# A change to a kernel

A Trainium2 kernel in raw Bass. Each change is traced through the code before it is run; then its result is given, and at the end why.

## The inputs

From the reference program:

~~~python
kernel_name = 'mk_early_fusion_d2_tok_img1024_r4_dbd7f9'
~~~

The reference program's inputs, by name, type and shape:

~~~text
x: float32 [16, 96, 96, 3]
txt: float32 [16, 77, 256]
L0_tok_W_proj: float32 [256, 768]
L0_tok_b_proj: float32 [256]
L0_tok_pos_emb: float32 [36, 256]
L0_attn_qkv_w: float32 [256, 768]
L0_attn_qkv_b: float32 [768]
L0_attn_out_w: float32 [256, 256]
L0_attn_out_b: float32 [256]
L0_ffn_up: float32 [8, 512, 256]
L0_ffn_gate: float32 [8, 512, 256]
L0_ffn_down: float32 [8, 256, 512]
L0_ffn_router: float32 [8, 256]
L0_ffn_w_up_s: float32 [512, 256]
L0_ffn_w_gate_s: float32 [512, 256]
L0_ffn_w_down_s: float32 [256, 512]
L1_attn_in_proj_w: float32 [512, 256]
L1_attn_in_proj_b: float32 [512]
L1_attn_conv_w: float32 [256, 1, 4]
L1_attn_conv_b: float32 [256]
L1_attn_x_proj_w: float32 [96, 256]
L1_attn_x_proj_b: float32 [96]
L1_attn_dt_proj_w: float32 [256, 64]
L1_attn_dt_proj_b: float32 [256]
L1_attn_A_log: float32 [1, 16]
L1_attn_D_param: float32 [256]
L1_attn_out_proj_w: float32 [256, 256]
L1_attn_out_proj_b: float32 [256]
L1_attn_skip_proj_w: float32 [256, 256]
L1_attn_skip_proj_b: float32 [256]
L1_ffn_clip_x: float32 [1]
L1_ffn_clip_down: float32 [1]
L1_ffn_w_gate: float32 [704, 256]
L1_ffn_w_up: float32 [704, 256]
L1_ffn_w_down: float32 [256, 704]
~~~

## The kernel

This version passes the check below. Parts that the changes do not touch are left out, as marked.

~~~python
from contextlib import ExitStack
import numpy as np
import concourse.bass as bass
from concourse import mybir
F32 = mybir.dt.float32
BF16 = mybir.dt.bfloat16
I32 = mybir.dt.int32
ALU = mybir.AluOpType
ACT = mybir.ActivationFunctionType
AX = mybir.AxisListType
P = 128
B, IMG, TXT, D = 16, 36, 77, 256
S = IMG + TXT
SROWS = S // 16 * 16
ATTN_LOADS = 9
T = B * S
KT = D // P
PATCH = 768
PK = PATCH // P
HEADS, HD = 16, 16
QUADS = HEADS // 4
HT8 = P // HD
EXPERTS, HID = 8, 512
HT = HID // P
EPS = 1e-5
LN_OPS, LN_VAR = 11, 7
CHOICE_OPS = 6
WORK = 9472
NEG = -1e30
UP, GATE, DOWN, EW = 0, KT * HID, 2 * KT * HID, 2 * KT * HID + HT * D
STATES, TAPS, RANK = 16, 4, 64
GB = 2
GROUPS = B // GB
N = GB * S
CHUNKS = STATES // 2
FFN, FT, FP = 704, 6, 128
FLAST = FFN - (FT - 1) * FP
QMAX = 127.0
ROUND = 1.5 * 2.0 ** 23
S4 = S + S % 2
AT_CONV, AT_SILU, AT_RANK, AT_RANK_OUT, AT_DT, AT_SOFTPLUS, AT_STEPS = 0, 1, 2, 3, 4, 4, 5
AT_GATE, AT_OUT, AT_RESID = 1, 1, 2
AT_NORMALISE, AT_TURN, AT_IN, AT_PAD = 4, 5, 6, 7
OPENING = 1
AT_SKIP = (3, 4)
FIRST_SEQS, OTHER_SEQS = slice(0, GB), slice(GB, B)
BUT_ONE_SEQS, ONE_SEQ = slice(0, B - 1), slice(B - 1, B)
ROUTER_BANKS = (0, 1, 3, 4)
TAIL_SEQS = 4
# ... lines 50 to 55 stand in the diff
C_ID, C_MQ, C_UP = 0, 128, 128 + S
C_REP = C_UP + S
C_E8 = C_REP + 32
C_K128 = C_E8 + EXPERTS
NK128 = (T + ETILE - 1) // ETILE
C_TILE = C_K128 + NK128
C_RES = C_TILE + ETILES
C_RES8 = C_RES + EXPERTS * B
C_TOKEN = C_RES8 + EXPERTS
C_NOBODY = C_TOKEN + B
NCONST = C_NOBODY + 1
class Seq:
    def __init__(self, eng, sem, base=0):
        self.eng, self.sem, self.base, self.n = eng, sem, base, 0
    def done(self, instruction):
        instruction.then_inc(self.sem, 1)
        self.n += 1
    def wait(self):
        self.eng.wait_ge(self.sem, self.base + self.n)
    def step(self, instruction):
        self.done(instruction)
        self.wait()
def build(nc, a, out):
    ctx = ExitStack()
    with ctx:
        def sb(name, shape, dt=F32):
            return ctx.enter_context(nc.sbuf_tensor(name, shape, dt))
        def sem(name):
            return ctx.enter_context(nc.semaphore(name))
        ps = ctx.enter_context(nc.psum_tensor("ps", [P, 8, 512], F32))
# ... lines 86 to 92 stand in the diff
        round_at = sb("round_at", [P, 2])
        stats = sb("stats", [S, B, 6])
        lnt = sb("lnt", [S, 6, B])
        mean = sb("mean", [S, B])
        rstd = sb("rstd", [S, B])
        shift = sb("shift", [S, B])
        arena = sb("arena", [P, EXPERTS * EW])
        work = sb("work", [P, WORK])
        ident = const[:, C_ID:C_ID + P]
        def psb(bank):
            return ps[:, bank, :].bitcast(BF16)
        def decay_ps(n):
            return ps[:, 4 + n, 0:KT * N].rearrange("p (q s) -> p q s", s=S)
        def view(store, at, shape, parts=P):
            n = int(np.prod(shape))
            v = store[0:parts, at:at + n]
            if len(shape) > 1:
                names = "abcd"[:len(shape)]
                v = v.rearrange(f"p ({' '.join(names)}) -> p {' '.join(names)}", **{k: s for k, s in zip(names[1:], shape[1:])})
            return v
        class Place:
            def __init__(self, store, at=0):
                self.store, self.at = store, at
            def take(self, shape, parts=P):
                v = view(self.store, self.at, shape, parts)
                self.at += int(np.prod(shape))
                assert self.at <= self.store.shape[1], self.at
                return v
        pl = Place(arena)
        patches = pl.take((PK, B * IMG))
        tok_w = pl.take((PK, D))
        tok_bias = pl.take((KT,))
        pos = pl.take((KT, IMG))
        tokT = pl.take((KT, B * IMG))
        pl = Place(work)
        qk_w = pl.take((KT, 2 * KT, P))
        qk_b = pl.take((2 * KT,))
        v_w = pl.take((KT, D))
        v_b = pl.take((D,), S)
        o_w = pl.take((KT, D))
        o_b = pl.take((D,), S)
        head_mask = pl.take((2,))
        xn = pl.take((D,), S)
        xT = pl.take((KT, S))
        qkT = pl.take((2 * KT, S))
        negmax = pl.take((HEADS,), S)
        vh = [pl.take((HEADS, 32), S) for _ in range(2)]
        probs = pl.take((QUADS, 4, S), S)
        probsT = pl.take((QUADS, 4, S), S)
        attn = pl.take((QUADS, S))
        rsum = pl.take((HEADS, 1), S)
        attn_n = pl.take((D,), S)
        attn_nT = pl.take((KT, S))
        assert pl.at <= WORK - D - 1
        zero = view(work, WORK - D - 1, (D + 1,))
        sh_w = sb("sh_w", [P, EW])
        xn2_all = sb("xn2", [P, B, D + 1])
        xn2_named = xn2_all[0:S]
        xn2 = xn2_named[:, :, 0:D]
# ... lines 152 to 157 stand in the diff
        rtop = pl.take((B, 1), S)
        rpick = pl.take((B, EXPERTS), S)
        chosen = pl.take((B, EXPERTS), S)
        prefix = pl.take((B, EXPERTS), S)
        total = pl.take((EXPERTS, B), S)
        summed = pl.take((EXPERTS, B), S)
        etiles = pl.take((EXPERTS, NK128), S)
        ecount = pl.take((EXPERTS,), S)
        esum = pl.take((EXPERTS,), S)
        ebase = pl.take((EXPERTS,), S)
        tile_ge = pl.take((ETILES, EXPERTS), S)
        tile_e = pl.take((ETILES,), S)
        slotf = pl.take((B,), S)
        s_gate = pl.take((2, 4 * S))
        raw_d = view(work, pl.at, (KT, FFN))
        s_hT = pl.take((HT, 4 * S))
        chosenb = sb("chosenb", [S, B, EXPERTS], BF16)
        upperb = sb("upperb", [S, S], BF16)
        onesb = sb("onesb", [S, S], BF16)
        slot = sb("slot", [S, B], I32)
        tile_expert = sb("tile_expert", [1, ETILES], I32)
        xg_named = [pl.take((D + 1,)) for _ in range(2)]
        xg = [t[:, 0:D] for t in xg_named]
        xgT = [pl.take((KT, ETILE)) for _ in range(2)]
        e_gate = [pl.take((HID,)) for _ in range(2)]
        e_h = [pl.take((HID,)) for _ in range(2)]
        e_hT = pl.take((HT, ETILE))
        e_y = [pl.take((D,)) for _ in range(2)]
        w_int = [pl.take((D // 2,), FP).bitcast(BF16) for _ in range(2)]
        slot_token = sb("slot_token", [P, ETILES], I32)
        apart = sb("apart", [P, ETILES])
        slots_in = nc.dram_tensor("slots_in", (SLOTS, D + 1), F32).ap()
        answers_e = nc.dram_tensor("answers_e", (T + SLOTS, D), F32).ap()
        pl = Place(sh_w)
        in_w = pl.take((KT, 2 * D))
        in_b = pl.take((2 * KT,))
        conv_w = pl.take((KT, TAPS))
        conv_b = pl.take((KT,))
        rank_w = pl.take((KT, RANK))
        rank_b = pl.take((1,), RANK)
        bc_w = pl.take((KT, 96))
# ... lines 199 to 207 left out
        pl = Place(xT2_flat)
# ... lines 209 to 232 left out
        guq = sb("guq", [P, KT, 2 * FT * FP], BF16)
        gq, uq = guq[:, :, 0:FT * FP], guq[:, :, FT * FP:2 * FT * FP]
        dq = sb("dq", [FP, FT, D], BF16)
        wscale = sb("wscale", [P, 3, FT])
        winv = sb("winv", [P, 2 * FT])
        clips = sb("clips", [P, 2])
        clip_sig = sb("clip_sig", [P, 2])
        raw_gu = xn2_all[0:FP, :, 0:D]
        pl = Place(arena)
        hid = pl.take((FT, T), FP)
# ... lines 243 to 257 left out
        xqT = pl.take((KT * T // 2,)).bitcast(BF16).rearrange("p (k t) -> p k t", k=KT)
        pl4 = Place(work)
        hq = pl4.take((FT * T // 2,), FP).bitcast(BF16).rearrange("p (m t) -> p m t", m=FT)
        const_in, tok_in, txt_in, attn_in = sem("const_in"), sem("tok_in"), sem("txt_in"), sem("attn_in")
        cast_done, pool_set = sem("cast_done"), sem("pool_set")
# ... lines 263 to 266 left out
        score_ps, negmax_ready = sem("score_ps"), sem("negmax_ready")
# ... lines 268 to 285 left out
        xn3_ready, x3T_ps, x3T_ready, xin_ps, res_ps = sem("xn3_ready"), sem("x3T_ps"), sem("x3T_ready"), sem("xin_ps"), sem("res_ps")
        xpad_ready, res_ready, conv_ps, xc_ready = sem("xpad_ready"), sem("res_ready"), sem("conv_ps"), sem("xc_ready")
        proj_ps, proj_ready, dt_ps, softplus_ready = sem("proj_ps"), sem("proj_ready"), sem("dt_ps"), sem("softplus_ready")
        sp_step, bc_step, bc3_ready, delta_ready, dx_ready = (sem("sp_step"), sem("bc_step"), sem("bc3_ready"), sem("delta_ready"),
                                                              sem("dx_ready"))
        b_ps, decay_ready, c_out, c_in = sem("b_ps"), sem("decay_ready"), sem("c_out"), [sem("c_in0"), sem("c_in1")]
        drive_ready, state_ready, read_ready, read_used = sem("drive_ready"), sem("state_ready"), sem("read_ready"), sem("read_used")
        yT_ready, ssm_ps, resid3_ready = sem("yT_ready"), sem("ssm_ps"), sem("resid3_ready")
        pair_ready, decay_zero, shift_ready = sem("pair_ready"), sem("decay_zero"), sem("shift_ready")
        patch_in = [sem(f"patch_in{n}") for n in range(PK // 2)]
        clip_in, ffn_d_in = sem("clip_in"), sem("ffn_d_in")
        ffn_in, wq_step, wq_ready, wqT_ps, wqT_ready = sem("ffn_in"), sem("wq_step"), sem("wq_ready"), sem("wqT_ps"), sem("wqT_ready")
        f_step, xn4_ready, amax_ready, amaxT_ps, scale_ready, scale_ps = (sem("f_step"), sem("xn4_ready"), sem("amax_ready"),
                                                                      sem("amaxT_ps"), sem("scale_ready"), sem("scale_ps"))
        dscale_ready, dscaleT_ps, clip_exp = sem("dscale_ready"), sem("dscaleT_ps"), sem("clip_exp")
        xq_ready, xqT_ps, xqT_ready = sem("xq_ready"), sem("xqT_ps"), sem("xqT_ready")
        fgate_ps, fup_ps, fgate_ready = sem("fgate_ps"), sem("fup_ps"), sem("fgate_ready")
        hid_even, hid_odd, fup_ready = sem("hid_even"), sem("hid_odd"), sem("fup_ready")
        hmax_ready, hq_even, hq_odd, fdown_ps, fy_ready, final_ready = (sem("hmax_ready"), sem("hq_even"), sem("hq_odd"),
                                                                     sem("fdown_ps"), sem("fy_ready"), sem("final_ready"))
        fscale_ready = sem("fscale_ready")
        xmax_ready, xround, xclip, hround, hclip = sem("xmax_ready"), sem("xround"), sem("xclip"), sem("hround"), sem("hclip")
        gathered, resid2_ready = [sem(f"gathered{n}") for n in range(B // 4)], sem("resid2_ready")
        block = ctx.enter_context(nc.Block())
        @block.sync
        def _(sp):
            for part in range(PK // 2):
                k = slice(2 * part, 2 * part + 2)
                sp.dma_start(tok_w[:, k, :], a["tok_w"][:, k, :]).then_inc(patch_in[part], 16)
                sp.dma_start(patches[:, k, :], a["patches"][:, k, :]).then_inc(patch_in[part], 16)
            sp.dma_start(tok_bias, a["tok_b"]).then_inc(tok_in, 16)
            sp.dma_start(pos, a["pos"]).then_inc(tok_in, 16)
            sp.dma_start(const[:, :], a["const"]).then_inc(const_in, 16)
            sp.dma_start(resid[IMG:S, :, :], a["txt"].rearrange("b s d -> s b d")).then_inc(txt_in, 16)
            for dst, name in ((qk_w, "qk_w"), (qk_b, "qk_b"), (v_w, "v_w"), (o_w, "o_w"), (head_mask, "head_mask")):
                sp.dma_start(dst, a[name]).then_inc(attn_in, 16)
            for dst, name in ((v_b, "v_b"), (o_b, "o_b")):
                sp.dma_start(dst[0:SROWS], a[name].broadcast_to([SROWS, D])).then_inc(attn_in, 16)
                sp.dma_start(dst[SROWS:S], a[name]).then_inc(attn_in, 16)
            for c, name in enumerate(("clip_x", "clip_h")):
                sp.dma_start(clips[:, c:c + 1], a[name].broadcast_to([P, 1])).then_inc(clip_in, 16)
# ... lines 327 to 333 stand in the diff
            for e in range(EXPERTS):
                sp.dma_start(arena[:, e * EW:(e + 1) * EW], a["ex_w"][e]).then_inc(experts_in, 16)
            sp.wait_ge(scattered, 16 * B)
            def load_tile(j, par, first):
                if not first:
                    sp.wait_ge(xgT_ps, j - 1)
                    sp.wait_ge(token_kept, 3 * j - 3)
                sp.dma_start(xg_named[par], slots_in[bass.ds(j * ETILE, ETILE), :]).then_inc(xg_in[par], 16)
            load_tile(0, 0, True)
            load_tile(1, 1, True)
            for n, name in enumerate(("f_gate", "f_up")):
                sp.dma_start(raw_gu[:, n * FT:(n + 1) * FT, :], a[name]).then_inc(ffn_in, 16)
            sp.wait_ge(sdown_ps, 8)
            for dst, name in ((in_w, "in_w"), (in_b, "in_b"), (conv_w, "conv_w"), (conv_b, "conv_b"), (rank_w, "rank_w"),
                              (rank_b, "rank_b"), (bc_w, "bc_w"), (bc_b, "bc_b"), (dt_w, "dt_w"), (dt_b, "dt_b"),
                              (d_par, "d_par"), (out_w, "out_w"), (skip_w, "skip_w"), (outskip_b, "outskip_b")):
                sp.dma_start(dst, a[name]).then_inc(ssm_in, 16)
            sp.dma_start(raw_d, a["f_down"]).then_inc(ffn_d_in, 16)
            sp.dma_start(a_neg, a["a_log"].broadcast_to([P, STATES])).then_inc(ssm_in, 16)
            with sp.Fori(0, (ETILES - 2) // 2) as i:
                j = 2 * i
                for par in range(2):
                    load_tile(j + par + 2, par, False)
            sp.wait_ge(wq_ready, 2 * FT)
            for par in range(2):
                sp.wait_ge(ey_out[par], 16 * (ETILES // 2))
            for n in range(B // 4):
                theirs = answers_e[4 * n * S:4 * (n + 1) * S].rearrange("(b s) d -> s b d", s=S)
                for rows in (slice(0, SROWS), slice(SROWS, S)):
                    sp.dma_start(xn2[rows, 4 * n:4 * n + 4, :], theirs[rows]).then_inc(gathered[n], 16)
            for g in range(GROUPS):
                par = g % 2
                sp.wait_ge(proj_ready, 4 * g + 2)
                sp.dma_start(c_rows[par], bc[STATES:2 * STATES, :]).then_inc(c_out, 16)
                sp.wait_ge(c_out, 16 * (g + 1))
                if g >= 2:
                    sp.wait_ge(read_ready, CHUNKS * (g - 1) + 2)
                sp.dma_start(c_all[par], c_rows[par].unsqueeze(0).broadcast_to([P, STATES, N])).then_inc(c_in[par], 16)
            for n in range(B // 2):
                sp.wait_ge(final_ready, 2 * n + 2)
                for rows in (slice(0, SROWS), slice(SROWS, S)):
                    sp.dma_start(out[2 * n:2 * n + 2, rows].rearrange("b s d -> s b d"), resid[rows, 2 * n:2 * n + 2, :]).then_inc(out_done, 16)
            sp.wait_ge(out_done, 16 * B)
        def pool_attention(pool):
            def spread_keys(b):
                pool.wait_ge(qk_ready, b + 1)
                pool.tensor_tensor(kz, qkT[:, KT:2 * KT, :].unsqueeze(2).broadcast_to([P, KT, 2, S]),
                                   head_mask.unsqueeze(1).unsqueeze(3).broadcast_to([P, KT, 2, S]), ALU.mult).then_inc(kz_ready, 1)
# ... lines 382 to 401 left out
        def pool_ssm(pool):
            def split(g, par):
                pool.wait_ge(proj_ready, 4 * g + 4)
                mid, low = slice(32, 64), slice(64, 96)
# ... lines 406 to 410 left out
            def step(g, par, c_loads, more=True):
                for c in range(CHUNKS):
# ... lines 413 to 422 left out
                    pool.tensor_tensor(read[kp], state[kp], c_all[par][:, 2 * c:2 * c + 2, :].unsqueeze(2).broadcast_to([P, 2, KT, N]), ALU.mult)\
# ... lines 424 to 435 left out
        @block.gpsimd
        def _(pool):
# ... lines 438 to 450 left out
            def keep_tokens(j):
                pool.wait_ge(xg_in[j % 2], 16 * (j // 2) + 16)
                named = xg_named[j % 2][:, D:D + 1]
                pool.tensor_scalar(apart[:, j:j + 1], named, float(T), float(P * j), ALU.is_ge, ALU.mult).then_inc(token_kept, 1)
# ... lines 455 to 470 left out
        def act_rstd(act, turn, seqs=slice(0, B), load=True):
# ... lines 472 to 477 left out
        def act_attention(act):
# ... lines 479 to 481 left out
            def exps(b, r):
                act.wait_ge(negmax_ready, QUADS * b + r + 1)
# ... lines 484 to 487 left out
            def turn_probs(b, r):
                act.wait_ge(probsT_ps, QUADS * b + r + 1)
                act.activation(probsT[:, r], ps[0:S, 3 + r, 0:4 * S].rearrange("p (j s) -> p j s", j=4), ACT.Copy).then_inc(turned_act, 1)
            def outputs(b):
                act.wait_ge(av_ps, b + 1)
                act.activation(attn, ps[:, 7, 0:QUADS * S].rearrange("p (r s) -> p r s", r=QUADS), ACT.Copy).then_inc(attn_copied, 1)
# ... lines 494 to 496 left out
            def step(b, back=True, more=True):
# ... lines 498 to 502 left out
                for r in range(1, QUADS):
# ... lines 504 to 571 left out
        def act_weights_down(act):
            for n in range(FT // 2):
                act.wait_ge(wqT_ps, 2 * FT + n + 1)
                for m in range(2 * n, 2 * n + 2):
                    rows = slice(0, FP if m < FT - 1 else FLAST)
                    last = act.activation(dq[rows, m, :], ps[rows, 1 + n, m % 2 * D:(m % 2 + 1) * D], ACT.Copy)
                last.then_inc(wqT_ready, 1)
        def act_ffn(act):
# ... lines 580 to 611 left out
            for piece in range(B // 2):
                if piece + 1 < B // 2:
                    round_hid(piece + 1)
                if piece % 2 == 1:
                    act.wait_ge(hclip, piece + 1)
                    cols = slice(2 * piece * S, (2 * piece + 2) * S)
                    act.activation(hq[:, :, cols], hid[:, :, cols], ACT.Identity, bias=round_at[0:FP, 1:2]).then_inc(hq_odd, 1)
        def act_ssm(act):
# ... lines 620 to 648 left out
            def projections(g, par, first=False):
# ... lines 650 to 653 left out
                for dst, rows in ((bc, 96), (bc_hi, 96), (bc3[par], 32)):
                    act.activation(dst[0:rows, :], ps[0:rows, 0, N:2 * N], ACT.Identity, bias=bc_b[0:rows, :]).then_inc(proj_ready, 1)
# ... lines 656 to 710 left out
            with act.Fori(0, (GROUPS - 4) // 2) as i:
                for half in range(2):
                    step(2 * i + 1 + half, 1 - half)
            step(GROUPS - 3, 1)
            step(GROUPS - 2, 0, turn_next=False)
            step(GROUPS - 1, 1, more=False, turn_next=False)
        @block.scalar
        def _(act):
            act_tokens(act)
            act_rstd(act, 0)
            act.wait_ge(clip_in, 2 * 16)
            act.activation(clip_sig[:, :], clips[:, :], ACT.Exp, scale=-1.0).then_inc(clip_exp, 1)
            act_attention(act)
            act_router(act)
            act_shared(act)
            act_experts(act)
            act_weights_down(act)
            act_rstd(act, 3, FIRST_SEQS)
            act_ssm(act)
            act_rstd(act, 6, LAST_SEQS, load=False)
            act_ffn(act)
        def dve_layernorm(dve, turn, seqs=slice(0, B)):
            q = Seq(dve, dve_ln, LN_OPS * turn)
            me, qe, mo, qo = (stats[:, seqs, k] for k in (1, 2, 4, 5))
            q.done(dve.tensor_tensor(lnt[:, 0, seqs], me, mo, ALU.add))
            q.done(dve.tensor_tensor(lnt[:, 1, seqs], me, mo, ALU.subtract))
            q.done(dve.tensor_tensor(lnt[:, 2, seqs], qe, qo, ALU.add))
            q.wait()
            q.done(dve.tensor_scalar(mean[:, seqs], lnt[:, 0, seqs], 0.5, None, ALU.mult))
            q.done(dve.tensor_scalar(lnt[:, 2, seqs], lnt[:, 2, seqs], 1.0 / D, EPS, ALU.mult, ALU.add))
            q.step(dve.tensor_tensor(lnt[:, 1, seqs], lnt[:, 1, seqs], lnt[:, 1, seqs], ALU.mult))
            q.step(dve.scalar_tensor_tensor(out=lnt[:, 2, seqs], in0=lnt[:, 1, seqs], scalar=0.25, in1=lnt[:, 2, seqs], op0=ALU.mult, op1=ALU.add))
            assert q.n == LN_VAR
            dve.wait_ge(act_ln, 2 * turn + 2)
            y, v, t = lnt[:, 3, seqs], lnt[:, 2, seqs], lnt[:, 4, seqs]
            q.step(dve.tensor_tensor(t, y, y, ALU.mult))
            q.step(dve.tensor_tensor(t, t, v, ALU.mult))
            q.step(dve.tensor_scalar(t, t, -0.5, 1.5, ALU.mult, ALU.add))
            q.step(dve.tensor_tensor(rstd[:, seqs], y, t, ALU.mult))
            assert q.n == LN_OPS
# ... lines 751 to 757 stand in the diff
            for m in range(KT):
# ... lines 759 to 765 stand in the diff
                    h = B // 2 * IMG
                    dve.tensor_tensor(tokT[:, m, c * h:(c + 1) * h].rearrange("p (b n) -> p b n", n=IMG),
                                      ps[:, 2 * m + c, 0:h].rearrange("p (b n) -> p b n", n=IMG),
                                      pos[:, m, :].unsqueeze(1).broadcast_to([P, B // 2, IMG]), ALU.add).then_inc(tokT_ready, 1)
            dve.wait_ge(txt_in, 16)
            for b in range(B):
                dve.wait_ge(img_ready, b // 2 + 1)
                dve.bn_stats(stats[:, b, :], resid[:, b, :]).then_inc(stats_done, 1)
            dve.wait_ge(stats_done, B)
        def dve_attention(dve):
            def normalise(b, first=False):
                if not first:
                    dve.wait_ge(xnT_ps, b)
                dve.tensor_scalar(xn, resid[:, b, :], mean[:, bass.ds(b, 1)], rstd[:, bass.ds(b, 1)], ALU.subtract, ALU.mult).then_inc(xn_ready, 1)
            def queries_keys(b):
                dve.wait_ge(qk_ps, b + 1)
                dve.tensor_tensor(qkT, ps[:, 1, 0:2 * KT * S].rearrange("p (t s) -> p t s", t=2 * KT),
                                  qk_b.unsqueeze(2).broadcast_to([P, 2 * KT, S]), ALU.add).then_inc(qk_ready, 1)
            def values(b, par):
                dve.wait_ge(v_ps, b + 1)
                dve.tensor_tensor(vh[par][:, :, 0:HD], ps[0:S, 0, 0:D].rearrange("p (h e) -> p h e", h=HEADS),
                                  v_b.rearrange("p (h e) -> p h e", h=HEADS), ALU.add).then_inc(v_ready, 1)
            def maxima(b):
                for r in range(QUADS):
                    dve.wait_ge(score_ps, QUADS * b + r + 1)
                    dve.tensor_reduce(negmax[:, 4 * r:4 * r + 4].unsqueeze(2), ps[0:S, 3 + r, 0:4 * S].rearrange("p (j s) -> p j s", j=4),
                                      AX.X, ALU.max, negate=True).then_inc(negmax_ready, 1)
            def turn_probs(b, r):
                dve.wait_ge(probsT_ps, QUADS * b + r + 1)
                dve.tensor_copy(probsT[:, r], ps[0:S, 3 + r, 0:4 * S].rearrange("p (j s) -> p j s", j=4)).then_inc(turned_dve, 1)
            def weigh(b):
                dve.wait_ge(attnT_ps, b + 1)
                heads = ps[0:S, 2, :].rearrange("p (h e) -> p h e", h=HEADS)
                dve.reciprocal(rsum, heads[:, :, HD:HD + 1]).then_inc(rsum_ready, 1)
                dve.wait_ge(rsum_ready, b + 1)
                dve.tensor_tensor(attn_n.rearrange("p (h e) -> p h e", h=HEADS), heads[:, :, 0:HD],
                                  rsum.broadcast_to([S, HEADS, HD]), ALU.mult).then_inc(attn_ready, 1)
            def add_resid(b):
                dve.wait_ge(oproj_ps, b + 1)
                dve.wait_ge(bias_added, b + 1)
# ... lines 806 to 844 left out
        def dve_router(dve):
# ... lines 846 to 852 left out
            q.step(dve.tensor_tensor(rpick, logits, rtop.broadcast_to([S, B, EXPERTS]), ALU.is_equal))
            e8 = const[0:S, C_E8:C_E8 + EXPERTS].unsqueeze(1).broadcast_to([S, B, EXPERTS])
            q.step(dve.tensor_tensor(rpick, rpick, e8, ALU.mult))
            q.step(dve.tensor_reduce(rtop, rpick, AX.X, ALU.min))
            q.step(dve.tensor_tensor(chosen, rtop.broadcast_to([S, B, EXPERTS]), e8, ALU.is_equal))
            assert q.n == CHOICE_OPS
            dve.tensor_copy(chosenb[:, :, :], chosen).then_inc(chosen_ready, 1)
        def dve_slots(dve):
# ... lines 861 to 864 left out
            q.step(dve.tensor_tensor_scan(summed.rearrange("p e b -> p (e b)"), const[0:S, C_RES:C_RES + EXPERTS * B],
                                          total.rearrange("p e b -> p (e b)"), 0.0, ALU.mult, ALU.add))
            q.step(dve.tensor_tensor(etiles, summed[:, :, B - 1:B].broadcast_to([S, EXPERTS, NK128]),
                                     const[0:S, C_K128:C_K128 + NK128].unsqueeze(1).broadcast_to([S, EXPERTS, NK128]), ALU.is_gt))
            q.step(dve.tensor_reduce(ecount, etiles, AX.X, ALU.add))
            q.step(dve.tensor_tensor_scan(esum, const[0:S, C_RES8:C_RES8 + EXPERTS], ecount, 0.0, ALU.mult, ALU.add))
            q.done(dve.tensor_tensor(ebase, esum, ecount, ALU.subtract))
            q.done(dve.tensor_tensor(summed, summed, total, ALU.subtract))
            q.step(dve.tensor_tensor(tile_ge, const[0:S, C_TILE:C_TILE + ETILES].unsqueeze(2).broadcast_to([S, ETILES, EXPERTS]),
                                     esum.unsqueeze(1).broadcast_to([S, ETILES, EXPERTS]), ALU.is_ge))
            q.step(dve.tensor_reduce(tile_e, tile_ge, AX.X, ALU.add))
            q.done(dve.tensor_scalar(tile_expert[:, :], tile_e[0:1, :], float(EXPERTS - 1), None, ALU.min))
            q.step(dve.scalar_tensor_tensor(out=summed, in0=ebase.unsqueeze(2).broadcast_to([S, EXPERTS, B]), scalar=float(ETILE),
# ... lines 878 to 1034 left out
        def dve_ssm_tables(dve):
# ... lines 1036 to 1042 left out
            dve.tensor_copy(pick, const[0:96, C_REP:C_REP + 32].unsqueeze(2).broadcast_to([96, 32, P])).then_inc(pick_done, 1)
        def dve_ssm(dve):
# ... lines 1045 to 1068 left out
            def drives(g, c, par):
# ... lines 1070 to 1073 left out
                dve.tensor_tensor(drive[kp], dx[par].unsqueeze(1).broadcast_to([P, 2, KT, N]),
                                  ps[:, 2 + kp, 0:2 * N].rearrange("p (n s) -> p n s", n=2).unsqueeze(2).broadcast_to([P, 2, KT, N]),
# ... lines 1076 to 1133 left out
        @block.vector
# ... lines 1135 to 1150 left out
                        for k in range(2 * part, 2 * part + 2):
                            last = pe.matmul(ps[:, 2 * m + c, 0:h], tok_w[:, k, m * P:(m + 1) * P], patches[:, k, c * h:(c + 1) * h],
                                             start=k == 0, stop=k == PK - 1)
                        if part == PK // 2 - 1:
                            last.then_inc(tok_ps, 1)
            pe.wait_ge(tokT_ready, 4)
            pe.wait_ge(const_in, 16)
            for pair in range(B // 2):
                bank = 4 + pair % 4
                if pair >= 4:
                    pe.wait_ge(img_ready, pair - 3)
                for r in range(2):
                    for m in range(KT):
                        b = 2 * pair + r
                        last = pe.transpose(ps[0:IMG, bank, r * D + m * P:r * D + (m + 1) * P], tokT[:, m, b * IMG:(b + 1) * IMG], ident)
                last.then_inc(tokback_ps, 1)
        def pe_attention(pe):
            def turn_x(b, after_v=True):
                pe.wait_ge(xn_ready, b + 1)
                if after_v:
                    pe.wait_ge(v_ready, b)
                for k in range(KT):
                    last = pe.transpose(ps[:, 0, k * S:(k + 1) * S], xn[:, k * P:(k + 1) * P], ident[0:S, 0:S])
                last.then_inc(xnT_ps, 1)
            def queries_keys(b):
                pe.wait_ge(xT_ready, b + 1)
                for t in range(2 * KT):
                    for k in range(KT):
                        last = pe.matmul(ps[:, 1, t * S:(t + 1) * S], qk_w[:, k, t, :], xT[:, k, :],
                                         start=k == 0, stop=k == KT - 1, skip_group_check=True)
                last.then_inc(qk_ps, 1)
            def values(b):
                for k in range(KT):
                    last = pe.matmul(ps[0:S, 0, 0:D], xT[:, k, :], v_w[:, k, :], start=k == 0, stop=k == KT - 1, skip_group_check=True)
                last.then_inc(v_ps, 1)
            def scores(b, first=False):
                pe.wait_ge(kz_ready, b + 1)
                for t in range(KT):
                    for r in range(QUADS):
                        if t == 0 and not first:
                            pe.wait_ge((turned_dve, turned_act)[r // 2], 2 * (b - 1) + r % 2 + 1)
# ... lines 1192 to 1200 stand in the diff
                    last = pe.transpose(ps[0:S, 3 + r, j * S:(j + 1) * S], probs[:, r, j, :], ident[0:S, 0:S])
                last.then_inc(probsT_ps, 1)
            def weighted(b, par):
                pe.wait_ge(v_ready, b + 1)
                pe.wait_ge(turned_dve, 2 * b + 2)
                pe.wait_ge(turned_act, 2 * b + 2)
                for r in range(QUADS):
                    for j in range(4):
                        c = slice(32 * j, 32 * j + 32)
                        last = pe.matmul(ps[c, 7, r * S:(r + 1) * S], vh[par][:, 4 * r + j, :], probsT[:, r, j, :],
                                         start=True, stop=True, tile_position=(0, 32 * j), skip_group_check=True)
                last.then_inc(av_ps, 1)
            def turn_heads(b, first=False):
                pe.wait_ge(attn_copied, b + 1)
                if not first:
                    pe.wait_ge(resid1_ready, b)
                for r in range(QUADS):
                    last = pe.transpose(ps[0:S, 2, r * P:(r + 1) * P], attn[:, r, :], ident)
                last.then_inc(attnT_ps, 1)
            def turn_back(b):
                pe.wait_ge(attn_ready, b + 1)
                for k in range(KT):
                    last = pe.transpose(ps[:, 2, k * S:(k + 1) * S], attn_n[:, k * P:(k + 1) * P], ident[0:S, 0:S])
                last.then_inc(attn_nT_ps, 1)
            def project(b):
                pe.wait_ge(attn_nT_ready, b + 1)
                for k in range(KT):
                    last = pe.matmul(ps[0:S, 2, 0:D], attn_nT[:, k, :], o_w[:, k, :], start=k == 0, stop=k == KT - 1)
                last.then_inc(oproj_ps, 1)
            def step(b, par, back=True, more=True, first_back=False):
                scores(b, first=not back)
                if back:
                    weighted(b - 1, 1 - par)
                if more:
                    turn_x(b + 1)
                turn_probs(b, 0)
                if more:
                    queries_keys(b + 1)
                turn_probs(b, 1)
                if back:
                    turn_heads(b - 1, first_back)
                turn_probs(b, 2)
                if more:
                    values(b + 1)
                turn_probs(b, 3)
                if back:
# ... lines 1247 to 1253 stand in the diff
            queries_keys(0)
            values(0)
            step(0, 0, back=False)
            step(1, 1, first_back=True)
            with pe.Fori(0, (B - 4) // 2) as i:
                for half in range(2):
                    step(2 * i + 2 + half, half)
            step(B - 2, 0)
            step(B - 1, 1, more=False)
            weighted(B - 1, 1)
            turn_heads(B - 1)
            for b in range(TAIL_SEQS):
                pe_turn2(pe, b)
            turn_back(B - 1)
            pe.wait_ge(moe_in, 32)
            for b in range(TAIL_SEQS):
                pe_score(pe, b)
            project(B - 1)
        def pe_score(pe, b):
            pe.wait_ge(xT2_ready, b + 1)
            for k in range(KT):
                last = pe.matmul(ps[0:S, 7, b * EXPERTS:(b + 1) * EXPERTS], xT2[:, k, b * S:(b + 1) * S], router_w[:, k, :],
                                 start=k == 0, stop=k == KT - 1, skip_group_check=True)
            last.then_inc(logits_ps, 1)
        def pe_turn2(pe, b):
            pe.wait_ge(xn2_ready, b + 1)
            if b >= 4:
                pe.wait_ge(xT2_ready, b - 3)
            for k in range(KT):
                last = pe.transpose(ps[:, ROUTER_BANKS[b % 4], k * S:(k + 1) * S], xn2[:, b, k * P:(k + 1) * P], ident[0:S, 0:S])
            last.then_inc(xn2T_ps, 1)
        def pe_router(pe):
            for b in range(TAIL_SEQS, B):
                if b == B - 1:
                    for earlier in range(TAIL_SEQS, B - 2):
                        pe_score(pe, earlier)
                pe_turn2(pe, b)
            for b in range(B - 2, B):
                pe_score(pe, b)
        def pe_counts(pe):
# ... lines 1294 to 1297 left out
        def pe_shared(pe):
            pe.wait_ge(xT2_ready, B)
            def group(g, between=None):
                for m in range(HT):
# ... lines 1302 to 1305 left out
                    for bank, at, done in ((3 + 2 * par, GATE, sgate_ps), (4 + 2 * par, UP, sup_ps)):
                        for k in range(KT):
                            last = pe.matmul(ps[:, bank, 0:4 * S], sh_w[:, at + k * HID + m * P:at + k * HID + (m + 1) * P],
# ... lines 1309 to 1311 left out
                for pair in range(2):
                    pe.wait_ge(sresid_ready, 2 * g + pair + 1)
                    for r in range(2):
                        for m in range(HT):
                            b = 2 * pair + r
                            last = pe.matmul(ps[0:S, pair, r * D:(r + 1) * D], s_hT[:, m, b * S:(b + 1) * S],
                                             sh_w[:, DOWN + m * D:DOWN + (m + 1) * D], start=m == 0, stop=m == HT - 1,
                                             skip_group_check=True)
# ... lines 1320 to 1331 left out
        def pe_experts(pe):
# ... lines 1333 to 1337 left out
            def gate_up(j, par, j_before=None):
                e = expert(j)
                pe.wait_ge(xgT_ready, j + 1)
                for bank, at, done in ((3 - 2 * par, GATE, egate_ps), (4 - 2 * par, UP, eup_ps)):
                    for k in range(KT):
                        last = pe.matmul(ps[:, bank, :], xgT[par][:, k, :], arena[:, bass.ds(e * EW + at + k * HID, HID)],
                                         start=k == 0, stop=k == KT - 1)
                    last.then_inc(done, 1)
                    if at == GATE and j_before is not None:
# ... lines 1347 to 1382 left out
        def pe_weights(pe, w, par):
            pe.wait_ge(wq_ready, w + 1)
            pe.wait_ge(wqT_ready, w + 2)
            for k in range(KT):
                last = pe.transpose(psb(7)[:, k * FP:(k + 1) * FP], w_int[par][:, k * P:(k + 1) * P], identb[0:FP, 0:FP])
            last.then_inc(wqT_ps, 1)
        def pe_weights_down(pe):
            pe.wait_ge(wq_ready, 2 * FT + 1)
            pe.wait_ge(eh_ready, ETILES)
            for n in range(FT // 2):
                for m in range(2 * n, 2 * n + 2):
                    rows = FP if m < FT - 1 else FLAST
                    for k in range(KT):
                        at = m % 2 * D + k * P
                        last = pe.transpose(ps[0:rows, 1 + n, at:at + P], raw_d[:, k, m * FP:m * FP + rows], ident)
                last.then_inc(wqT_ps, 1)
        def pe_ffn(pe):
            def keep_busy(products):
                for _ in range(products):
                    pe.matmul(ps[:, 4, 0:4 * S], identb[:, :], xqT[:, 0, 0:4 * S], start=True, stop=True)
# ... lines 1403 to 1408 left out
            for g in range(FG):
                pe.wait_ge(xq_ready, g + 1)
                for k in range(KT):
                    if g > 1:
                        pe.wait_ge(xqT_ready, KT * (g - 2) + k + 1)
                    for r in range(4):
                        last = pe.transpose(psb(2 * (g % 2) + k)[:, r * S4:r * S4 + S], xqb[g % 2][:, r, k * P:(k + 1) * P], identb[0:S, 0:S])
# ... lines 1416 to 1431 left out
            for k in range(KT):
                last = pe.matmul(ps[:, 6, k * P:(k + 1) * P], onesf[:, :], diag_d[:, k, :], start=True, stop=True, skip_group_check=True)
            last.then_inc(dscaleT_ps, 1)
            keep_busy(12)
            for b in range(B):
# ... lines 1437 to 1439 left out
                for m in range(FT):
                    rows = slice(0, FP if m < FT - 1 else FLAST)
                    last = pe.matmul(ps[0:S, b % 4, 0:D], hq[rows, m, b * S:(b + 1) * S], dq[rows, m, :], start=m == 0, stop=m == FT - 1)
                last.then_inc(fdown_ps, 1)
        def pe_ssm(pe):
# ... lines 1445 to 1452 left out
            def project_in(g, par, half, first=False):
# ... lines 1454 to 1456 left out
                for m in range(half * KT, half * KT + KT):
                    for k in range(KT):
                        last = pe.matmul(ps[:, 1 - m // KT, m % KT * N:(m % KT + 1) * N], in_w[:, k, m * P:(m + 1) * P], x3T[par][:, k, :],
                                         start=k == 0, stop=k == KT - 1, skip_group_check=True)
                    if m % KT == KT - 1:
                        last.then_inc((xin_ps, res_ps)[m // KT], 1)
            def convolve(g):
                pe.wait_ge(xpad_ready, KT * g + KT)
                for m in range(KT):
                    for t in range(TAPS):
                        last = pe.matmul(ps[:, 1, m * N:(m + 1) * N], conv_diag[:, m, t, :], xpad[:, m, :, t:t + S],
                                         start=t == 0, stop=t == TAPS - 1, skip_group_check=True)
                last.then_inc(conv_ps, 1)
            def project_x(g, par):
                pe.wait_ge(xc_ready, KT * g + KT)
                pe.wait_ge(res_ready, KT * g + KT)
                for w, rows, at in ((rank_w, RANK, 0), (bc_w, 96, N)):
                    for k in range(KT):
                        last = pe.matmul(ps[0:rows, 0, at:at + N], w[:, k, :], xc[par][:, k, :], start=k == 0, stop=k == KT - 1,
                                         skip_group_check=True)
                last.then_inc(proj_ps, 1)
            def project_dt(g):
                pe.wait_ge(proj_ready, 4 * g + 1)
                for m in range(KT):
                    last = pe.matmul(ps[:, 1, m * N:(m + 1) * N], dt_w[:, m * P:(m + 1) * P], rankT, start=True, stop=True, skip_group_check=True)
                last.then_inc(dt_ps, 1)
            def spread(g, c, par):
# ... lines 1484 to 1488 left out
                for n in range(2):
                    last = pe.matmul(ps[:, 2 + kp, n * N:(n + 1) * N], pick[:, 2 * c + n, :], bc3[par], start=True, stop=True, skip_group_check=True)
                last.then_inc(b_ps, 1)
            def reduce(g, c, par):
                k, kp = g * CHUNKS + c, c % 2
                if c == 0:
                    pe.wait_ge(yT_ready, g + 1)
                    for m in range(KT):
                        pe.matmul(ps[:, 6, m * N:(m + 1) * N], d_diag[:, m, :], xc[par][:, m, :], start=m == 0, stop=False,
                                  skip_group_check=True)
                if c < CHUNKS - 1:
                    pe.wait_ge(pair_ready, (CHUNKS - 1) * g + c + 1)
                    pe.matmul(ps[:, 6, 0:KT * N], ident, read[kp][:, 0].rearrange("p k s -> p (k s)"), start=False,
                              stop=False, skip_group_check=True).then_inc(read_used, 1)
                else:
                    pe.wait_ge(read_ready, k + 3)
                    for n in range(2):
                        last = pe.matmul(ps[:, 6, 0:KT * N], ident, read[kp][:, n].rearrange("p k s -> p (k s)"), start=False,
                                         stop=n == 1, skip_group_check=True)
                    last.then_inc(read_used, 1)
            def skip(g, par, r):
                if r == 0:
                    pe.matmul(ps[0:S, 7, 0:GB * D].rearrange("p (b d) -> p b d", b=GB), ones2[:, 0:S],
                              outskip_b.unsqueeze(1).broadcast_to([2, GB, D]), start=True, stop=False, skip_group_check=True)
                for k in range(KT):
                    pe.matmul(ps[0:S, 7, r * D:(r + 1) * D], x3T[par][:, k, r * S:(r + 1) * S], skip_w[:, k, :], start=False,
                              stop=False, skip_group_check=True)
            def project_out(g):
                pe.wait_ge(yT_ready, g + 2)
                for r in range(GB):
                    for k in range(KT):
                        last = pe.matmul(ps[0:S, 7, r * D:(r + 1) * D], yT[:, k, r * S:(r + 1) * S], out_w[:, k, :], start=False,
                                         stop=k == KT - 1, skip_group_check=True)
# ... lines 1522 to 1572 left out
        @block.tensor
# ... lines 1574 to 1582 left out
def _constants():
    c = np.zeros((P, NCONST), np.float32)
    c[:, C_ID:C_ID + P] = np.eye(P)
    q, k = np.arange(S)[:, None], np.arange(S)[None, :]
    c[:S, C_MQ:C_MQ + S] = np.where(k > q, NEG, 0.0)
# ... lines 1588 to 1595 left out
    c[:, C_NOBODY] = T + np.arange(P)
# ... lines 1597 to 1599 left out
def _layout(x, n):
# ... lines 1601 to 1603 left out
    a["tok_w"] = _tiles(n["L0_tok_W_proj"].T)
    a["tok_b"] = n["L0_tok_b_proj"].reshape(KT, P).T
    a["pos"] = _tiles(n["L0_tok_pos_emb"].T)
# ... lines 1607 to 1609 left out
    a["qk_b"] = qkv_b[:2 * D].reshape(2 * KT, P).T
    heads = np.array([8 * (j // 2) + 2 * r + j % 2 for r in range(QUADS) for j in range(4)])
# ... lines 1612 to 1615 left out
    a["router_w"] = _tiles(n["L0_ffn_router"].T)
    def expert(gate, up, down):
        return np.concatenate([_tiles(w.T).reshape(P, -1) for w in (up, gate, down)], axis=1)
# ... lines 1619 to 1622 left out
    a["in_w"], a["in_b"] = _tiles(m["in_proj_w"].T), m["in_proj_b"].reshape(2 * KT, P).T
    a["conv_w"] = m["conv_w"].reshape(KT, P, TAPS).transpose(1, 0, 2)
    a["conv_b"] = m["conv_b"].reshape(KT, P).T
    a["rank_w"], a["rank_b"] = _tiles(m["x_proj_w"][:RANK].T), m["x_proj_b"][:RANK, None]
    a["bc_w"] = _tiles(np.tile(m["x_proj_w"][RANK:], (3, 1)).T)
    a["bc_b"] = np.tile(m["x_proj_b"][RANK:], 3)[:, None]
    a["dt_w"], a["dt_b"] = m["dt_proj_w"].T, m["dt_proj_b"].reshape(KT, P).T
    a["a_log"], a["d_par"] = m["A_log"], m["D_param"].reshape(KT, P).T
    a["out_w"], a["skip_w"] = _tiles(m["out_proj_w"].T), _tiles(m["skip_proj_w"].T)
# ... lines 1632 to 1637 left out
    a["const"] = _constants()
# ... lines 1639 to 1650 left out
~~~

## The check

Each version is built for the chip and then run in the instruction-level simulator with its race detector on. The run must end, and the outputs must be finite and agree with the reference within bounds. A version can fail by a data race, a semaphore race, a deadlock, NaN or inf, wrong values, a read of memory that it has not written, or a refusal by the build. The simulator fills memory that was never written with NaN and refuses most reads of bytes that still belong to an earlier tile.

## Change 1, to the kernel above

~~~diff
--- before.py
+++ after.py
@@ -50,6 +50,7 @@
 FIRST_TURNS = (2, 7)
 EARLY_SEQS, LAST_SEQS = slice(0, B - GB), slice(B - GB, B)
 FG = 4
+CASTS = 3 + 2 * (P // 32) ** 2
 ETILE = 128
 ETILES = (T + EXPERTS * (ETILE - 1)) // ETILE
 SLOTS = ETILES * ETILE
@@ -86,7 +87,6 @@
         resid = sb("resid", [S, B, D])
         const = sb("const", [P, NCONST])
         identb = sb("identb", [P, P], BF16)
-        mask_q = sb("mask_q", [S, S], BF16)
         ones2 = sb("ones2", [2, P])
         ones = ones2[0:1, :]
         onesf = sb("onesf", [P, P])
@@ -152,6 +152,9 @@
         xT2_flat = sb("xT2", [P, KT * T])
         xT2 = xT2_flat[:, :].rearrange("p (k t) -> p k t", k=KT)
         kz = view(xT2_flat, 0, (KT, 2, S))
+        last_rows = KT * T - QUADS * S
+        pick_q = view(xT2_flat, last_rows, (QUADS * S // 2,)).bitcast(BF16).rearrange("p (r s) -> p r s", r=QUADS)
+        mask_q = view(xT2_flat, last_rows + QUADS * S // 2, (QUADS * S // 2,)).bitcast(BF16).rearrange("p (r s) -> p r s", r=QUADS)
         pl = Place(work)
         router_w = sb("router_w", [P, KT, EXPERTS])
         logits = pl.take((B, EXPERTS), S)
@@ -327,7 +330,7 @@
             for dst, name in ((router_w[:, :, :], "router_w"), (sh_w[:, :], "sh_w")):
                 sp.dma_start(dst, a[name]).then_inc(moe_in, 16)
             sp.wait_ge(pool_set, 1)
-            sp.wait_ge(cast_done, 4 + KT + 2)
+            sp.wait_ge(cast_done, CASTS + KT + 2)
             sp.dma_start(slots_in.rearrange("(t p) d -> p t d", p=P),
                          zero.unsqueeze(1).broadcast_to([P, ETILES, D + 1])).then_inc(slots_zeroed, 16)
             sp.wait_ge(tokback_ps, B // 2)
@@ -751,7 +754,11 @@
         def dve_tokens(dve):
             dve.wait_ge(const_in, 16)
             dve.tensor_copy(identb[:, :], ident).then_inc(cast_done, 1)
-            dve.tensor_copy(mask_q[:, :], const[0:S, C_MQ:C_MQ + S]).then_inc(cast_done, 1)
+            for r in range(QUADS):
+                for j in range(QUADS):
+                    at, block = slice(32 * ((j + r) % QUADS), 32 * ((j + r) % QUADS) + 32), slice(32 * j, 32 * j + 32)
+                    dve.tensor_copy(pick_q[at, r, :], const[block, C_ID:C_ID + S]).then_inc(cast_done, 1)
+                    dve.tensor_copy(mask_q[at, r, :], const[block, C_MQ:C_MQ + S]).then_inc(cast_done, 1)
             dve.tensor_copy(upperb[:, :], const[0:S, C_UP:C_UP + S]).then_inc(cast_done, 1)
             dve.memset(onesb[:, :], 1.0).then_inc(cast_done, 1)
             dve.wait_ge(tok_in, 32)
@@ -759,7 +766,7 @@
                 dve.tensor_scalar(pos[:, m, :], pos[:, m, :], tok_bias[:, m:m + 1], None, ALU.add).then_inc(cast_done, 1)
             dve.tensor_copy(zero[:, D:D + 1], const[:, C_NOBODY:C_NOBODY + 1]).then_inc(cast_done, 1)
             dve.tensor_copy(xn2_named[:, :, D], const[0:S, C_TOKEN:C_TOKEN + B]).then_inc(cast_done, 1)
-            dve.wait_ge(cast_done, 4 + KT)
+            dve.wait_ge(cast_done, CASTS + KT)
             for m in range(KT):
                 for c in range(2):
                     dve.wait_ge(tok_ps, 2 * m + c + 1)
@@ -1192,9 +1199,15 @@
                         rows = slice(32 * r, 32 * r + 32)
                         pe.matmul(ps[0:S, 3 + r, 2 * t * S:2 * (t + 1) * S], qkT[rows, t, :], kz[rows, t, :, :],
                                   start=t == 0, stop=False, tile_position=(32 * r, 0), skip_group_check=True)
-                for r in range(QUADS):
-                    pe.matmul(ps[0:S, 3 + r, 0:4 * S], identb[0:S, 0:S], mask_q[:, :].unsqueeze(1).broadcast_to([S, 4, S]),
-                              start=False, stop=True, skip_group_check=True).then_inc(score_ps, 1)
+                for j in range(QUADS):
+                    for r in range(QUADS):
+                        i = (j + r) % QUADS
+                        rows, keys = slice(32 * i, 32 * i + 32), slice(32 * j, S)
+                        last = pe.matmul(ps[0:S, 3 + r, 0:4 * S].rearrange("p (h s) -> p h s", h=4)[:, :, keys], pick_q[rows, r, :],
+                                         mask_q[rows, r, keys].unsqueeze(1).broadcast_to([32, 4, S - 32 * j]), start=False,
+                                         stop=j == QUADS - 1, tile_position=(32 * i, 0), skip_group_check=True)
+                        if j == QUADS - 1:
+                            last.then_inc(score_ps, 1)
             def turn_probs(b, r):
                 pe.wait_ge(probs_ready, QUADS * b + r + 1)
                 for j in range(4):
@@ -1247,7 +1260,7 @@
                     turn_back(b - 1)
                     project(b - 1)
             pe.wait_ge(attn_in, ATTN_LOADS * 16)
-            pe.wait_ge(cast_done, 4)
+            pe.wait_ge(cast_done, CASTS)
             pe.wait_ge(pool_set, 7)
             pe.wait_ge(img_ready, B // 2)
             turn_x(0, after_v=False)
~~~

### Trace

1. The hunks in the diff's order.
 - `CASTS = 3 + 2 * (P // 32) ** 2` is a new constant, 35.
 - The SBUF tensor `mask_q` [S, S] BF16 goes.
 - `pick_q` and `mask_q` become bf16 views over the end of `xT2_flat`.
 - The SP wait on `cast_done` becomes `CASTS + KT + 2`.
 - `dve_tokens` makes 32 block copies in place of one mask copy, and its wait on `cast_done` becomes `CASTS + KT`.
 - In `scores`, four 113-row mask matmuls become sixteen 32-row ones into banks 3 to 6, with `score_ps` on the last round.
 - The PE wait before attention becomes `CASTS`.

2. Counts of `cast_done`. DVE increments once for `identb`, 4*4*2 = 32 times for the blocks, once for `upperb` and once for `onesb`: 35, which equals CASTS. The `pos` loop brings 37, then `zero` and `xn2_named` bring 39. PE waits for 35, so both tables are complete before it passes. DVE waits for 37 and SP for 39, both reachable. All printed increments come from the one strict-FIFO engine, so a threshold is met by one set of increments only.

3. View arithmetic. S = 113, T = 1808, KT*T = 3616. `last_rows` = 3616 - 452 = 3164. `pick_q` takes 226 fp32 words at 3164 to 3389, which is 452 bf16 elements, exactly 4*113. `mask_q` takes 3390 to 3615 and ends on the store's end. Both start on 4-byte multiples. No memory is added; the old `mask_q` is freed.

4. Do other users of `xT2_flat` overwrite the tables early? `kz` is columns 0 to 451, so it is disjoint. The tables sit in k = 1, tokens 1356 to 1807, which are sequences 12 to 15 (1356 = 12*113). The attention tail turns only `for b in range(TAIL_SEQS)`, sequences 0 to 3. Sequences 12 to 15 are transposed in `pe_router`, whose loop starts at `TAIL_SEQS`, after `scores(B - 1)` on the PE queue. The copy into `xT2` for b = 12 is in left-out lines, but its data come from a transpose that raises `xn2T_ps` later on PE. The Trainium skill's TensorE page states that matmuls start and complete in program order, so that increment follows the last mask read. The SSM's `Place(xT2_flat)` has its lines left out; its region holds `xT2` data for the router and the shared expert, so an SSM tensor placed there cannot be filled before attention and kept.

5. The DVE copies. For r = 1, j = 0: `at` = 32:64, `block` = 0:32, so the source starts in quadrant 0 and the destination in quadrant 1. Each copy has one SBUF input and 32 partitions starting on a quadrant boundary. The two-input hang rule needs two SBUF tensor inputs and does not apply. For j = 3, `block` = 96:128, within the 128 rows of `const`. Source and destination are both SBUF, and `dve.wait_ge(const_in, 16)` precedes them. For each r, (j+r)%4 runs over all four quadrants, so every partition of every r is written: no NaN is left. The local name `block` shadows the Block object only inside `dve_tokens`, whose body does not use the decorator.

6. Rows 113 to 127. `np.eye(P)` gives zero in columns 0 to 112 there, and `c[:S, C_MQ:...]` leaves zero mask. The extra 15 contraction rows at j = 3 contribute 0*0.

7. The mathematics. Quadrant i = (j+r)%4 holds query rows 32j to 32j+31 under index r in both tables; the matmul reads `pick_q[rows, r, :]` and `mask_q[rows, r, keys]` with the same i and r. Output [s, key] gets mask[s, key] for s in the block and 0 for other s, since NEG is finite. `keys` = 32j to S: for q ≥ 32j every masked key k > q lies in that range. Trip j = 0 covers 113 keys, j = 1 81, j = 2 49, j = 3 17. The sum over j is the full causal mask.

8. Operands. The output viewed as [113, 4, n] has at most 452 columns, inside one bank. Weights and moving data are both bf16 on the same 32 partitions, and `tile_position=(32 * i, 0)` matches the start partition 32i; the output starts at partition 0, which matches column 0.

9. Accumulation. In bank 3+r the t = 0 score matmul starts with True, clears the bank's bits and sets those of columns 0 to 225. The t = 1 matmul finds clear bits in 226 to 451 and overwrites. All 452 bits are then set, so mask matmuls with `start=False` add. Nothing else raises `start` in these banks within the round.

10. Do different row tiles write one bank at the same time? The PSUM page warns that this collides and that software must prevent it. Bank 3 is written by row tile 0 at j = 0, 1 at j = 1, 2 at j = 2 and 3 at j = 3, with no semaphore between. Scores and j = 0 use row tile r for bank 3+r, so that step keeps one tile per bank. At j = 1, r = 0, tile 1 is needed, and it is occupied by (j = 0, r = 1), issued after (j = 0, r = 0). As matmuls complete in order, tile 1 comes free after bank 3's previous write has streamed. For r = 1 and 2 the same holds with tiles 2 and 3.

11. The wrap: (j = 1, r = 3) uses tile 0, which has been free longest, while bank 6 was last written by (j = 0, r = 3) on tile 3. But (j = 1, r = 2) needs tile 3 and precedes it, and starts are in program order, so (j = 1, r = 3) cannot start until tile 3 has finished streaming bank 6's write. The rounds j = 2 and 3 repeat this with shorter streams. The rotation thus separates same-bank writes by tile occupancy. This is an order by structure, not by a semaphore; a detector that demands a wait between row tiles would object, so a residue of doubt remains.

12. `score_ps` increments. Only j = 3 increments, r = 0 to 3 in order, so QUADS*b + r + 1 is still reached when bank 3+r is complete. DVE's `maxima` then reads bank 3+r while PE is in later banks. The next `scores` waits on `turned_dve` and `turned_act` at t = 0 as before, so no bank is rewritten before it is read.

13. Weighing. Counts, coverage, mask values, liveness of the borrowed `xT2` bytes and bits all close. The riskiest new access is the write of bank 3+r from row tile `(j + r) % QUADS`; it closes through the loop order `for j` outside `for r` together with in-order starts. The remaining possibility is a reported bank conflict between row tiles. The forecast is a pass.

Verdict before the run: it passes the check (chance of passing: 71 in 100).

### Result

The version failed with a data race.

~~~text
PsumBankConflict: PSUM bank conflict (core 0): PE WRITE(ps) and the earlier PE WRITE(ps) both use PSUM bank 3, partitions 0-31, and nothing orders them: the earlier instruction is PE instruction #77 and engine PE is only synchronized with PE instructions through #66. PSUM collision: two Tensor Engine matmuls from different row tiles (stationary operands at SBUF partitions 0 and 32, tiling mode 32x128) write the same PSUM bank quadrant (partitions 0-112 and 0-112) without ordering. The PE array runs different row tiles of one tiling mode concurrently; on trn2 this is NRT error 1004 (PSUM_COLLISION) at 4 or more fp32 columns per matmul and silently wrong sums at 1-2 columns.
Prior Instruction I-3882 :  PE Matmult out=[dt.float32@ps_set+1536:[[4096, 113], [1, 452]]] in=[dt.bfloat16@xT2_set+6780:[[7232, 32], [0, 4], [1, 113]], dt.bfloat16@xT2_set+6328:[[7232, 32], [1, 113]]] start_tensor_calc=False stop_tensor_calc=False tile_size=(32, 128) tile_position=(0, 0) 
Current Instruction I-3886 :  PE Matmult out=[dt.float32@ps_set+1568:[[4096, 113], [113, 4], [1, 81]]] in=[dt.bfloat16@xT2_set+238236:[[7232, 32], [0, 4], [1, 81]], dt.bfloat16@xT2_set+237752:[[7232, 32], [1, 113]]] start_tensor_calc=False stop_tensor_calc=False tile_size=(32, 128) tile_position=(32, 0) 
~~~

## Trying a fix

The message sets I-3882, a write of bank 3 (offset 1536) from tile position (0, 0), against I-3886, which writes bank 3 at 1568 from (32, 0). They are (j = 0, r = 0) and (j = 1, r = 0): `i = (j + r) % QUADS` moves bank 3 + r to another row tile each round. The four products issued between them add no wait. Different row tiles run concurrently, so in-order starts do not part their writes, contrary to steps 10 and 11. Banks 4 to 6 have the same slip. Every write of a bank in `scores` must come from one row tile. The score products already use tile r for bank 3 + r, so the mask products should too. That needs block j at quadrant r under index j, which fits the same tables; semaphore waits would instead break up the rounds.

~~~diff
--- before.py
+++ after.py
@@ -757,7 +757,7 @@
             for r in range(QUADS):
                 for j in range(QUADS):
-                    at, block = slice(32 * ((j + r) % QUADS), 32 * ((j + r) % QUADS) + 32), slice(32 * j, 32 * j + 32)
-                    dve.tensor_copy(pick_q[at, r, :], const[block, C_ID:C_ID + S]).then_inc(cast_done, 1)
-                    dve.tensor_copy(mask_q[at, r, :], const[block, C_MQ:C_MQ + S]).then_inc(cast_done, 1)
+                    at, block = slice(32 * r, 32 * r + 32), slice(32 * j, 32 * j + 32)
+                    dve.tensor_copy(pick_q[at, j, :], const[block, C_ID:C_ID + S]).then_inc(cast_done, 1)
+                    dve.tensor_copy(mask_q[at, j, :], const[block, C_MQ:C_MQ + S]).then_inc(cast_done, 1)
             dve.tensor_copy(upperb[:, :], const[0:S, C_UP:C_UP + S]).then_inc(cast_done, 1)
             dve.memset(onesb[:, :], 1.0).then_inc(cast_done, 1)
@@ -1202,9 +1202,8 @@
                 for j in range(QUADS):
                     for r in range(QUADS):
-                        i = (j + r) % QUADS
-                        rows, keys = slice(32 * i, 32 * i + 32), slice(32 * j, S)
-                        last = pe.matmul(ps[0:S, 3 + r, 0:4 * S].rearrange("p (h s) -> p h s", h=4)[:, :, keys], pick_q[rows, r, :],
-                                         mask_q[rows, r, keys].unsqueeze(1).broadcast_to([32, 4, S - 32 * j]), start=False,
-                                         stop=j == QUADS - 1, tile_position=(32 * i, 0), skip_group_check=True)
+                        rows, keys = slice(32 * r, 32 * r + 32), slice(32 * j, S)
+                        last = pe.matmul(ps[0:S, 3 + r, 0:4 * S].rearrange("p (h s) -> p h s", h=4)[:, :, keys], pick_q[rows, j, :],
+                                         mask_q[rows, j, keys].unsqueeze(1).broadcast_to([32, 4, S - 32 * j]), start=False,
+                                         stop=j == QUADS - 1, tile_position=(32 * r, 0), skip_group_check=True)
                         if j == QUADS - 1:
                             last.then_inc(score_ps, 1)
~~~

Bank 3 + r is now written by row tile r in both score products and in all four mask rounds, so no pair of row tiles shares a bank there. The 32 copies still fill every quadrant and index, the count stays 35, and the mask sum is unchanged. The remaining risk is a fault that the early stop hid, likely a use of the borrowed `xT2_flat` bytes in left-out lines. That risk is modest, so a pass is expected. Chance of passing: 86 in 100.

The patched version passed the check.

The run confirms that one row tile per bank satisfies the check; the patched version was not run on a chip. The patch cures the fault: the sixteen narrow products and the borrowed tables stay, no wait is added, and only the rotation over quadrants is given up. Both hunks passed together, so neither is proven alone. "The four products" between the writes are three, r = 1 to 3. "Must" is too strong, since waits could order them too.

## Why change 1 failed

The deciding rule is in the PSUM page and the message: row tiles of one tiling mode may run together, must not write one bank at the same time, and software must order them. Queue order is not enough. Before the change, the score products gave each bank one row tile, and the mask matmul took 113 rows of `identb[0:S, 0:S]` with no `tile_position`, so it was no 32-row tile.

The page measured error 1004 for such pairs at 4 or more columns. Whether the matmuls issued in between keep these writes apart on a chip is not run and not settled.

The trace in hindsight. Steps 10 and 11 went wrong. Step 10 quoted the right warning and found "no semaphore between", then closed it with "tile 1 comes free after bank 3's previous write has streamed"; step 11 called that "an order by structure". The TensorE page gives program-order completion, yet shows different row tiles starting about 4 ns apart, and says one matmul's drain overlaps the next one's fill, so having streamed is not having landed. The PSUM page puts the synchronization on software.

The pair was findable by tabulating `(bank, i)`: bank 3 meets tiles 0, 1, 2, 3, and the mask loop contains no wait. In the patched version the same table gives bank 3 + r tile r alone. Step 13 repeated the error ("it closes through the loop order") and left the true fault as a remaining possibility.

Step 4's claim that an SSM tensor in `Place(xT2_flat)` cannot be filled before attention rests on left-out lines. The trace's counts, such as 35 in step 2 and 3164 in step 3, recompute correctly.

To carry over. When matmuls are placed in row tiles, whether or not they accumulate, tabulate PSUM bank against row tile. If a bank meets two row tiles of one tiling mode and no semaphore wait between the two writes covers the earlier one, neither issue order nor presumed tile occupancy counts as ordering.
